# Start-up and tail rescheduling of a fused linear-attention plus quantised-FFN kernel: load order, weight sums on the scalar engine, early projection tiles, last-batch FFN2 accumulation

A Trainium2 kernel in raw Bass, reviewed for correctness before it was run.

## The reference

~~~python
import numpy as np
import jax
import jax.numpy as jnp
def _softmax(x, axis=-1):
    return jax.nn.softmax(x, axis=axis)
def _gelu(x):
    return jax.nn.gelu(x, approximate=True)
def _silu(x):
    return jax.nn.silu(x)
def _sigmoid(x):
    return jax.nn.sigmoid(x)
def _layernorm(x, axis=-1, eps=1e-05):
    m = jnp.mean(x, axis=axis, keepdims=True)
    v = jnp.var(x, axis=axis, keepdims=True)
    return (x - m) / jnp.sqrt(v + eps)
def _scatter_add(tgt, idx, src, axis=0):
    return tgt.at[idx].add(src)
def _segment_sum(src, seg, n):
    return jax.ops.segment_sum(src, seg, n)
kernel_name = 'mk_seq_postln_d1_jaxref_r4_168f1f'
def setup_inputs(seed: int=0):
    np.random.seed(seed)
    _w = jnp.asarray
    def _L0_attn_setup():
        import jax, jax.numpy as jnp
        import numpy as np
        EMBED_DIM = 256
        NUM_HEADS = 16
        HEAD_DIM = EMBED_DIM // NUM_HEADS
        def _kernel_exp(x):
            return jnp.exp(x - jnp.max(x, axis=-1, keepdims=True))
        key = jax.random.key(seed)
        ks = jax.random.split(key, 9)
        s = 1.0 / np.sqrt(EMBED_DIM)
        inp = {'x': jax.random.normal(ks[0], (4, 2048, EMBED_DIM), dtype=jnp.float32)}
        for i, name in enumerate(['q', 'k', 'v', 'o']):
            inp[f'W{name}'] = jax.random.uniform(ks[1 + 2 * i], (EMBED_DIM, EMBED_DIM), jnp.float32, -s, s)
            inp[f'b{name}'] = jax.random.uniform(ks[2 + 2 * i], (EMBED_DIM,), jnp.float32, -s, s)
        return inp
    _L0_attn_in = _L0_attn_setup()
    def _L0_ffn_setup():
        import jax, jax.numpy as jnp
        import numpy as np
        EPS = 1e-05
        def _quantize(W):
            gamma = jnp.mean(jnp.abs(W))
            return jnp.clip(jnp.round(W / (gamma + EPS)), -1.0, 1.0)
        key = jax.random.key(seed)
        k_x, k_w1, k_b1, k_w2, k_b2 = jax.random.split(key, 5)
        n_embd = 256
        d_ff = 4 * n_embd
        B, S = (4, 1024)
        bound1 = 1.0 / np.sqrt(n_embd)
        bound2 = 1.0 / np.sqrt(d_ff)
        x = jax.random.normal(k_x, (B, S, n_embd), dtype=jnp.float32)
        W1 = jax.random.uniform(k_w1, (d_ff, n_embd), jnp.float32, -bound1, bound1)
        b1 = jax.random.uniform(k_b1, (d_ff,), jnp.float32, -bound1, bound1)
        W2 = jax.random.uniform(k_w2, (n_embd, d_ff), jnp.float32, -bound2, bound2)
        b2 = jax.random.uniform(k_b2, (n_embd,), jnp.float32, -bound2, bound2)
        return {'x': x, 'W1': W1, 'b1': b1, 'W2': W2, 'b2': b2}
    _L0_ffn_in = _L0_ffn_setup()
    _d = {'L0_attn_x': _L0_attn_in['x'], 'L0_attn_Wq': _L0_attn_in['Wq'], 'L0_attn_bq': _L0_attn_in['bq'], 'L0_attn_Wk': _L0_attn_in['Wk'], 'L0_attn_bk': _L0_attn_in['bk'], 'L0_attn_Wv': _L0_attn_in['Wv'], 'L0_attn_bv': _L0_attn_in['bv'], 'L0_attn_Wo': _L0_attn_in['Wo'], 'L0_attn_bo': _L0_attn_in['bo'], 'L0_ffn_W1': _L0_ffn_in['W1'], 'L0_ffn_b1': _L0_ffn_in['b1'], 'L0_ffn_W2': _L0_ffn_in['W2'], 'L0_ffn_b2': _L0_ffn_in['b2']}
    _x0 = _d['L0_attn_x']
    _d['L0_attn_x'] = jax.random.normal(jax.random.fold_in(jax.random.key(seed), 1), (16, 512, 256), dtype=_x0.dtype)
    del _x0
    return _d
def reference(L0_attn_x, L0_attn_Wq, L0_attn_bq, L0_attn_Wk, L0_attn_bk, L0_attn_Wv, L0_attn_bv, L0_attn_Wo, L0_attn_bo, L0_ffn_W1, L0_ffn_b1, L0_ffn_W2, L0_ffn_b2):
    def _L0_attn_ref(x, Wq, bq, Wk, bk, Wv, bv, Wo, bo):
        import jax, jax.numpy as jnp
        import numpy as np
        EMBED_DIM = 256
        NUM_HEADS = 16
        HEAD_DIM = EMBED_DIM // NUM_HEADS
        def _kernel_exp(x):
            return jnp.exp(x - jnp.max(x, axis=-1, keepdims=True))
        b, s, e = x.shape
        def proj(W, bias):
            return (x @ W.T + bias).reshape(b, s, NUM_HEADS, HEAD_DIM).transpose(0, 2, 1, 3)
        q = proj(Wq, bq)
        k = proj(Wk, bk)
        v = proj(Wv, bv)
        q_kern = _kernel_exp(q)
        k_kern = _kernel_exp(k)
        kv = jnp.einsum('bhsd,bhse->bhde', k_kern, v)
        k_sum = jnp.sum(k_kern, axis=2)
        denom = jnp.einsum('bhqd,bhd->bhq', q_kern, k_sum) + 1e-06
        y = jnp.einsum('bhqd,bhde->bhqe', q_kern, kv) / denom[..., None]
        y = y.transpose(0, 2, 1, 3).reshape(b, s, e)
        return y @ Wo.T + bo
    def _L0_ffn_ref(x, W1, b1, W2, b2):
        import jax, jax.numpy as jnp
        import numpy as np
        EPS = 1e-05
        def _quantize(W):
            gamma = jnp.mean(jnp.abs(W))
            return jnp.clip(jnp.round(W / (gamma + EPS)), -1.0, 1.0)
        Wq1 = _quantize(W1)
        Wq2 = _quantize(W2)
        h = jax.nn.relu(jnp.einsum('bsd,fd->bsf', x, Wq1) + b1)
        out = jnp.einsum('bsf,df->bsd', h, Wq2) + b2
        return out
    x = L0_attn_x
    x = _layernorm(x + _L0_attn_ref(x, L0_attn_Wq, L0_attn_bq, L0_attn_Wk, L0_attn_bk, L0_attn_Wv, L0_attn_bv, L0_attn_Wo, L0_attn_bo), axis=-1)
    x = _layernorm(x + _L0_ffn_ref(x, L0_ffn_W1, L0_ffn_b1, L0_ffn_W2, L0_ffn_b2), axis=-1)
    return x
_drawn_inputs = setup_inputs
def setup_inputs(seed=0):
    import zlib
    import numpy as np
    out = dict(_drawn_inputs(seed))
    spreads = {}
    factors = {'L0_attn_Wq': 8.0,
     'L0_attn_bq': 24.817,
     'L0_attn_Wk': 8.0,
     'L0_attn_bk': 23.091,
     'L0_attn_Wv': 3.863,
     'L0_attn_bv': 2.863,
     'L0_ffn_b1': 21.866,
     'L0_ffn_b2': 64.0}
    for name, (base, spread) in spreads.items():
        noise = np.random.default_rng([zlib.crc32(name.encode()), seed]).standard_normal(out[name].shape)
        drawn = base * np.exp(spread * noise) if base else spread * noise
        out[name] = jnp.asarray(drawn.astype(out[name].dtype))
    for name, factor in factors.items():
        out[name] = (out[name] * factor).astype(out[name].dtype)
    return out
~~~

## The kernel before

This version passed the check below.

~~~python
from contextlib import ExitStack
import numpy as np
import concourse.bass as bass
from concourse import mybir
F32 = mybir.dt.float32
F32R = mybir.dt.float32r
ALU = mybir.AluOpType
ACT = mybir.ActivationFunctionType
AX_X = mybir.AxisListType.X
P = 128
LN_EPS = 1e-5
Q_EPS = 1e-5
DEN_EPS = 1e-6
def attention_ffn_block(nc, x, x_t, wqk_t, bqk, wv_t, bv, wo_t, bo, w1_t, b1, w2_t, b2, ident_c, mask_c, out):
    NB, S, D = x.shape
    F = w1_t.shape[1]
    HEADS = 16
    HD = D // HEADS
    NJ = S // P
    ND = D // P
    NF = F // P
    NR = 4
    assert NJ == 4 and ND == 2 and NB % 2 == 0 and NB >= 4
    with ExitStack() as ctx:
        def sb(name, shape, dt=F32):
            return ctx.enter_context(nc.sbuf_tensor(name, shape, dt))
        def sem(name):
            return ctx.enter_context(nc.semaphore(name))
        wqk = sb("wqk", [P, ND, 2 * D])
        wv = sb("wv", [P, ND, D])
        wo = sb("wo", [P, ND, D])
        w1 = sb("w1", [P, ND * F])
        w2 = sb("w2", [P, NF * D])
        w1q = sb("w1q", [P, ND * F], F32R)
        w2q = sb("w2q", [P, NF * D], F32R)
        below = sb("below", [P, ND * F])
        bqk_rows = sb("bqk_rows", [P, 2 * D])
        bo_rows = sb("bo_rows", [P, D])
        b2_rows = sb("b2_rows", [P, D])
        bv_col = sb("bv_col", [P, ND])
        b1_col = sb("b1_col", [P, NF])
        ident = sb("ident", [P, P])
        mask = sb("mask", [P, HEADS])
        ones = sb("ones", [P, P])
        minus_half = sb("minus_half", [P, NJ])
        wsum = sb("wsum", [P, 2])
        thr = sb("thr", [P, 2])
        neg_thr = sb("neg_thr", [P, 2])
        xs = [sb(f"xs{p}", [P, NJ, D]) for p in range(2)]
        xt = [sb(f"xt{p}", [P, ND, S]) for p in range(2)]
        x_bo = sb("x_bo", [P, NJ, D])
        qk_pre = sb("qk_pre", [P, 2, 2 * D])
        qk_max = sb("qk_max", [P, 2, 2 * HEADS])
        qk_exp = sb("qk_exp", [P, NJ, 2 * D])
        k_pair = sb("k_pair", [P, 2, D])
        k_tok = sb("k_tok", [P, D])
        gt = sb("gt", [P, ND, D])
        k_sum = sb("k_sum", [P, D])
        qk_sum = sb("qk_sum", [P, NJ, D])
        den = sb("den", [P, NJ, HEADS])
        den_eps = sb("den_eps", [P, NJ, HEADS])
        rden = sb("rden", [P, NJ, HEADS])
        kv_raw = sb("kv_raw", [P, D])
        kv_t = sb("kv_t", [P, D])
        m = sb("m", [P, ND, D])
        q_t = sb("q_t", [P, ND, S])
        r1 = sb("r1", [P, NJ, D])
        st1 = sb("st1", [P, NJ, 6])
        mv1 = sb("mv1", [P, NJ, 2])
        ve1 = sb("ve1", [P, NJ])
        rstd1 = sb("rstd1", [P, NJ])
        shift1 = sb("shift1", [P, NJ])
        x1 = sb("x1", [P, NJ, D])
        x1_b2 = sb("x1_b2", [P, NJ, D])
        x1_hi = sb("x1_hi", [P, ND, S], F32R)
        x1_lo = sb("x1_lo", [P, ND, S], F32R)
        h_full = sb("h_full", [P, NR, S])
        h_hi = sb("h_hi", [P, NF, S], F32R)
        h_lo = sb("h_lo", [P, NF, S], F32R)
        r2 = sb("r2", [P, NJ, D])
        st2 = sb("st2", [P, NJ, 6])
        mv2 = sb("mv2", [P, NJ, 2])
        ve2 = sb("ve2", [P, NJ])
        rstd2 = sb("rstd2", [P, NJ])
        shift2 = sb("shift2", [P, NJ])
        res = [sb(f"res{p}", [P, NJ, D]) for p in range(2)]
        ps = ctx.enter_context(nc.psum_tensor("ps", [P, 8, 512], F32))
        WORK = 0
        MID = 2
        TOK = 4
        TRN = 6
        F1_BANKS = (WORK, WORK + 1, TRN, TRN + 1)
        s_w = {n: sem(f"s_{n}") for n in ("wqk", "bqk", "wv", "ident", "mask", "bv", "bo", "wo", "w1", "w2", "b1", "b2")}
        s_x = [sem(f"s_x{p}") for p in range(2)]
        s_xt = [sem(f"s_xt{p}") for p in range(2)]
        s_out = [sem(f"s_out{p}") for p in range(2)]
        const_set = sem("const_set")
        w_abs = sem("w_abs")
        w_total = sem("w_total")
        w_thr = sem("w_thr")
        w_below = sem("w_below")
        w_quant = sem("w_quant")
        qk_done = sem("qk_done")
        qk_added = sem("qk_added")
        qk_maxed = sem("qk_maxed")
        qk_shift = sem("qk_shift")
        exp_done = sem("exp_done")
        g_done = sem("g_done")
        gt_ready = sem("gt_ready")
        qt_done = sem("qt_done")
        qt_ready = sem("qt_ready")
        k_paired = sem("k_paired")
        k_tok_ready = sem("k_tok_ready")
        ksum_done = sem("ksum_done")
        ksum_ready = sem("ksum_ready")
        q_times_ksum = sem("q_times_ksum")
        den_ready = sem("den_ready")
        q_ready = sem("q_ready")
        kv_done = sem("kv_done")
        kv_biased = sem("kv_biased")
        kv_ready = sem("kv_ready")
        m_done = sem("m_done")
        m_ready = sem("m_ready")
        o_done = sem("o_done")
        xbo_ready = sem("xbo_ready")
        r1_done = sem("r1_done")
        st1_done = sem("st1_done")
        mv1_done = sem("mv1_done")
        ve1_done = sem("ve1_done")
        rstd1_done = sem("rstd1_done")
        shift1_done = sem("shift1_done")
        x1_ready = sem("x1_ready")
        x1b2_ready = sem("x1b2_ready")
        x1t_done = sem("x1t_done")
        x1hi_ready = sem("x1hi_ready")
        x1lo_ready = sem("x1lo_ready")
        f1_done = sem("f1_done")
        h_ready = sem("h_ready")
        hhi_odd = sem("hhi_odd")
        hlo_ready = sem("hlo_ready")
        f2_done = sem("f2_done")
        r2_done = sem("r2_done")
        st2_done = sem("st2_done")
        mv2_done = sem("mv2_done")
        ve2_done = sem("ve2_done")
        rstd2_done = sem("rstd2_done")
        shift2_done = sem("shift2_done")
        res_ready = sem("res_ready")
        def run_slots(eng, slot, peeled=1, last_looped=NB - 2):
            for b in range(peeled):
                slot(b // 2, b % 2)
            with eng.Fori(peeled // 2, last_looped // 2) as k:
                slot(k, 1)
                slot(k + 1, 0)
            for b in range(last_looped + 1, NB):
                slot(b // 2, b % 2)
        block = ctx.enter_context(nc.Block())
        @block.sync
        def _(sp):
            def load(b, k, p):
                sp.dma_start(xt[p][:, :, :], x_t[b].rearrange("(c p) t -> p c t", p=P)).then_inc(s_xt[p], 16)
                sp.dma_start(xs[p][:, :, :], x[b].rearrange("(p j) c -> p j c", j=NJ)).then_inc(s_x[p], 16)
            def weight(name, dst, src):
                sp.dma_start(dst, src).then_inc(s_w[name], 16)
            weight("wqk", wqk[:, :, :], wqk_t.rearrange("(c p) n -> p c n", p=P))
            load(0, 0, 0)
            weight("bqk", bqk_rows[:, :], bqk.to_broadcast([P, 2 * D]))
            weight("w1", w1[:, :].rearrange("p (c n) -> p c n", c=ND), w1_t.rearrange("(c p) n -> p c n", p=P))
            weight("w2", w2[:, :].rearrange("p (c n) -> p c n", c=NF), w2_t.rearrange("(c p) n -> p c n", p=P))
            weight("ident", ident[:, :], ident_c)
            weight("mask", mask[:, :], mask_c)
            weight("bv", bv_col[:, :], bv)
            weight("wv", wv[:, :, :], wv_t.rearrange("(c p) n -> p c n", p=P))
            weight("bo", bo_rows[:, :], bo.to_broadcast([P, D]))
            weight("wo", wo[:, :, :], wo_t.rearrange("(c p) n -> p c n", p=P))
            weight("b1", b1_col[:, :], b1)
            weight("b2", b2_rows[:, :], b2.to_broadcast([P, D]))
            load(1, 0, 1)
            def store(m, k, p):
                sp.wait_ge(res_ready, NJ * m + NJ)
                sp.dma_start(out[m].rearrange("(p j) c -> p j c", j=NJ), res[p][:, :, :]).then_inc(s_out[p], 16)
            def slot(k, p):
                b = 2 * k + p
                looped = not isinstance(b, int)
                if looped or b + 2 < NB:
                    sp.wait_ge(g_done, b + 1)
                    sp.wait_ge(xbo_ready, b + 1)
                    sp.wait_ge(qk_done, NJ * b + NJ)
                    load(b + 2, k + 1, p)
                if looped or b > 0:
                    store(b - 1, k - 1 + p, 1 - p)
            run_slots(sp, slot, last_looped=NB - 4)
            store(NB - 1, NB // 2 - 1, 1)
            for p in range(2):
                sp.wait_ge(s_out[p], 16 * (NB // 2))
        @block.tensor
        def _(pe):
            def mm(dst, lhs, rhs, start, stop):
                return nc.tensor.matmul(dst, lhs, rhs, start=start, stop=stop)
            def qk_tile(n, kn, pn, j):
                bank = ps[:, WORK + j % 2, :]
                if j >= 2:
                    pe.wait_ge(qk_added, NJ * n + j - 1)
                for c in range(ND):
                    last = mm(bank, xt[pn][:, c, j * P:(j + 1) * P], wqk[:, c, :], c == 0, c == ND - 1)
                last.then_inc(qk_done, 1)
            def k_total(n, first):
                pe.wait_ge(k_tok_ready, n + 1)
                if first:
                    pe.wait_ge(const_set, 2)
                mm(ps[:, MID + 1, 0:D], ones[:, :], k_tok[:, :], True, True).then_inc(ksum_done, 1)
            def g_and_k_total(n, kn, pn, first):
                if not first:
                    pe.wait_ge(r1_done, 2 * n)
                pe.wait_ge(exp_done, NJ * n + NJ)
                pe.wait_ge(s_x[pn], 16 * (kn + 1))
                for c in range(ND):
                    for j in range(NJ):
                        last = mm(ps[:, MID, c * D:(c + 1) * D], xs[pn][:, j, c * P:(c + 1) * P],
                                  qk_exp[:, j, D:2 * D], j == 0, j == NJ - 1)
                    if c == 0:
                        k_total(n, first)
                last.then_inc(g_done, 1)
            def kv_product(n):
                pe.wait_ge(ksum_ready, n + 1)
                pe.wait_ge(gt_ready, n + 1)
                for h in range(ND):
                    for c in range(ND):
                        last = mm(ps[:, MID + 1, h * P:(h + 1) * P], wv[:, c, h * P:(h + 1) * P],
                                  gt[:, c, h * P:(h + 1) * P], c == 0, c == ND - 1)
                last.then_inc(kv_done, 1)
            def m_product(n):
                pe.wait_ge(kv_ready, n + 1)
                for h in range(ND):
                    last = mm(ps[:, MID, h * D:(h + 1) * D], kv_t[:, h * P:(h + 1) * P], wo[:, h, :], True, True)
                last.then_inc(m_done, 1)
            def q_transpose(n, free):
                if not free:
                    pe.wait_ge(r2_done, 2 * n - 2)
                pe.wait_ge(q_ready, n + 1)
                for c in range(ND):
                    for j in range(NJ):
                        last = nc.tensor.transpose(ps[:, TOK + c, j * P:(j + 1) * P],
                                                   qk_exp[:, j, c * P:(c + 1) * P], ident[:, :])
                    last.then_inc(qt_done, 1)
            def ffn1(b, chunks):
                for f in chunks:
                    if f >= NR:
                        pe.wait_ge(h_ready, NF * b + f - NR + 1)
                    for c in range(ND):
                        for part in (x1_hi, x1_lo):
                            last = mm(ps[:, F1_BANKS[f % NR], :], w1q[:, c * F + f * P:c * F + (f + 1) * P],
                                      part[:, c, :], c == 0 and part is x1_hi, c == ND - 1 and part is x1_lo)
                    last.then_inc(f1_done, 1)
            def ffn2(m):
                pe.wait_ge(hlo_ready, NF * m + NF)
                for j in range(NJ):
                    for f in range(NF):
                        for part in (h_hi, h_lo):
                            last = mm(ps[:, TOK + j // 2, (j % 2) * D:(j % 2 + 1) * D],
                                      part[:, f, j * P:(j + 1) * P], w2q[:, f * D:(f + 1) * D],
                                      f == 0 and part is h_hi, f == NF - 1 and part is h_lo)
                    if j % 2 == 1:
                        last.then_inc(f2_done, 1)
            def slot(k, p):
                b = 2 * k + p
                is_int = isinstance(b, int)
                first, final = is_int and b == 0, is_int and b == NB - 1
                n, kn, pn = b + 1, k + p, 1 - p
                if not final:
                    pe.wait_ge(s_xt[pn], 16 * (kn + 1))
                    if not first:
                        pe.wait_ge(h_ready, NF * b - 2)
                    qk_tile(n, kn, pn, 0)
                    qk_tile(n, kn, pn, 1)
                if first:
                    pe.wait_ge(s_w["wo"], 16)
                    m_product(0)
                    pe.wait_ge(s_w["ident"], 16)
                    q_transpose(0, True)
                pe.wait_ge(m_ready, b + 1)
                pe.wait_ge(kv_biased, ND * b + ND)
                pe.wait_ge(qt_ready, ND * b + ND)
                for j in range(NJ):
                    for c in range(ND):
                        last = mm(ps[:, MID + j // 2, (j % 2) * D:(j % 2 + 1) * D],
                                  q_t[:, c, j * P:(j + 1) * P], m[:, c, :], c == 0, c == ND - 1)
                    if j % 2 == 1:
                        last.then_inc(o_done, 1)
                if not final:
                    qk_tile(n, kn, pn, 2)
                    qk_tile(n, kn, pn, 3)
                if not first:
                    ffn2(b - 1)
                pe.wait_ge(x1_ready, NJ * b + NJ)
                if not first:
                    pe.wait_ge(h_ready, NF * b)
                for c in range(ND):
                    for j in range(NJ):
                        last = nc.tensor.transpose(ps[:, TRN + c, j * P:(j + 1) * P],
                                                   x1[:, j, c * P:(c + 1) * P], ident[:, :])
                    last.then_inc(x1t_done, 1)
                if not final:
                    g_and_k_total(n, kn, pn, False)
                if first:
                    pe.wait_ge(w_quant, 1)
                pe.wait_ge(x1lo_ready, ND * b + ND)
                if not final:
                    pe.wait_ge(qk_added, NJ * n + NJ)
                ffn1(b, range(4))
                if not final:
                    kv_product(n)
                ffn1(b, range(4, 6))
                if not final:
                    m_product(n)
                    q_transpose(n, first)
                ffn1(b, range(6, NF))
            pe.wait_ge(s_w["wqk"], 16)
            pe.wait_ge(s_xt[0], 16)
            for j in range(NJ):
                qk_tile(0, 0, 0, j)
            g_and_k_total(0, 0, 0, True)
            pe.wait_ge(s_w["wv"], 16)
            kv_product(0)
            pe.wait_ge(w_abs, 2)
            pe.wait_ge(qk_added, NJ)
            mm(ps[:, WORK, 0:2], ones[:, :], wsum[:, :], True, True).then_inc(w_total, 1)
            pe.wait_ge(w_thr, 1)
            run_slots(pe, slot)
            ffn2(NB - 1)
        @block.scalar
        def _(act):
            def exp_tile(n, j):
                act.wait_ge(qk_shift, NJ * n + j + 1)
                nc.scalar.activation(qk_exp[:, j, :], qk_pre[:, j % 2, :], ACT.Exp).then_inc(exp_done, 1)
            def m_and_qt(n, first):
                act.wait_ge(m_done, n + 1)
                if not first:
                    act.wait_ge(o_done, 2 * n)
                nc.scalar.copy(m[:, :, :], ps[:, MID, :].rearrange("p (c d) -> p c d", c=ND)).then_inc(m_ready, 1)
                for c in range(ND):
                    act.wait_ge(qt_done, ND * n + c + 1)
                    nc.scalar.copy(q_t[:, c, :], ps[:, TOK + c, :]).then_inc(qt_ready, 1)
            def k_sum_out(n, first):
                act.wait_ge(ksum_done, n + 1)
                if not first:
                    act.wait_ge(kv_biased, ND * n)
                nc.scalar.copy(k_sum[:, :], ps[:, MID + 1, 0:D]).then_inc(ksum_ready, 1)
            def gt_out(n, first):
                act.wait_ge(g_done, n + 1)
                if not first:
                    act.wait_ge(kv_done, n)
                nc.scalar.copy(gt[:, :, :], ps[:, MID, :].rearrange("p (c d) -> p c d", c=ND)).then_inc(gt_ready, 1)
            def normalise(dst, r, rstd, shift, ready):
                for j in range(NJ):
                    nc.scalar.activation(dst[:, j, :], r[:, j, :], ACT.Identity, scale=rstd[:, j:j + 1],
                                         bias=shift[:, j:j + 1]).then_inc(ready, 1)
            def normalise2(mb, km, pm, early):
                act.wait_ge(shift2_done, mb + 1)
                if not early:
                    act.wait_ge(s_out[pm], 16 * km)
                normalise(res[pm], r2, rstd2, shift2, res_ready)
            def hidden(b, first, chunks):
                for f in chunks:
                    act.wait_ge(f1_done, NF * b + f + 1)
                    if not first or f >= NR:
                        act.wait_ge(hlo_ready, NF * b + f - NR + 1)
                    bank, bias = ps[:, F1_BANKS[f % NR], :], b1_col[:, f:f + 1]
                    if f % 2 == 0:
                        nc.scalar.activation(h_hi[:, f, :], bank, ACT.Relu, bias=bias)
                    nc.scalar.activation(h_full[:, f % NR, :], bank, ACT.Relu, bias=bias).then_inc(h_ready, 1)
            def slot(k, p):
                b = 2 * k + p
                is_int = isinstance(b, int)
                first, final = is_int and b == 0, is_int and b == NB - 1
                n = b + 1
                if first:
                    m_and_qt(0, True)
                if not final:
                    act.wait_ge(g_done, n)
                    act.wait_ge(qt_done, ND * n)
                    act.wait_ge(k_paired, n)
                    for j in range(3):
                        exp_tile(n, j)
                act.wait_ge(shift1_done, b + 1)
                if not first:
                    act.wait_ge(x1t_done, ND * b)
                    act.wait_ge(x1b2_ready, b)
                normalise(x1, r1, rstd1, shift1, x1_ready)
                if not final:
                    exp_tile(n, 3)
                if not first:
                    act.wait_ge(f1_done, NF * b)
                for c in range(ND):
                    act.wait_ge(x1t_done, ND * b + c + 1)
                    nc.scalar.copy(x1_hi[:, c, :], ps[:, TRN + c, :]).then_inc(x1hi_ready, 1)
                if not final:
                    k_sum_out(n, False)
                    gt_out(n, False)
                if first:
                    act.wait_ge(s_w["b1"], 16)
                else:
                    act.wait_ge(f2_done, 2 * b)
                hidden(b, first, range(2))
                if not first:
                    normalise2(b - 1, k - 1 + p, 1 - p, is_int and b <= 2)
                hidden(b, first, range(2, 6))
                if not final:
                    m_and_qt(n, False)
                hidden(b, first, range(6, NF))
            for j in range(NJ):
                exp_tile(0, j)
            k_sum_out(0, True)
            gt_out(0, True)
            run_slots(act, slot, peeled=3)
            normalise2(NB - 1, NB // 2 - 1, 1, False)
        @block.vector
        def _(dve):
            def qk_add(n, j, first=False):
                dve.wait_ge(qk_done, NJ * n + j + 1)
                if not first or j >= 2:
                    dve.wait_ge(exp_done, NJ * n + j - 1)
                nc.vector.tensor_tensor(qk_pre[:, j % 2, :], ps[:, WORK + j % 2, :], bqk_rows[:, :],
                                        ALU.add).then_inc(qk_added, 1)
            def qk_top(n, j):
                heads = qk_pre[:, j % 2, :].rearrange("p (h e) -> p h e", e=HD)
                dve.wait_ge(qk_added, NJ * n + j + 1)
                nc.vector.tensor_reduce(qk_max[:, j % 2, :], heads, AX_X, ALU.max).then_inc(qk_maxed, 1)
            def qk_less_top(n, j):
                heads = qk_pre[:, j % 2, :].rearrange("p (h e) -> p h e", e=HD)
                dve.wait_ge(qk_maxed, NJ * n + j + 1)
                nc.vector.tensor_tensor(heads, heads, qk_max[:, j % 2, :].unsqueeze(2).to_broadcast([P, 2 * HEADS, HD]),
                                        ALU.subtract).then_inc(qk_shift, 1)
            def q_normalise(n):
                q = qk_exp[:, :, 0:D]
                dve.wait_ge(exp_done, NJ * n + NJ)
                dve.wait_ge(ksum_ready, n + 1)
                nc.vector.tensor_tensor(qk_sum[:, :, :], q, k_sum[:, :].unsqueeze(1).to_broadcast([P, NJ, D]),
                                        ALU.mult).then_inc(q_times_ksum, 1)
                dve.wait_ge(q_times_ksum, n + 1)
                nc.vector.tensor_reduce(den[:, :, :].rearrange("p j h -> p (j h)"),
                                        qk_sum[:, :, :].rearrange("p j (h e) -> p (j h) e", e=HD), AX_X,
                                        ALU.add).then_inc(den_ready, 1)
                dve.wait_ge(den_ready, 3 * n + 1)
                nc.vector.tensor_scalar(den_eps[:, :, :], den[:, :, :], DEN_EPS, None, ALU.add).then_inc(den_ready, 1)
                dve.wait_ge(den_ready, 3 * n + 2)
                nc.vector.reciprocal(rden[:, :, :], den_eps[:, :, :]).then_inc(den_ready, 1)
                dve.wait_ge(den_ready, 3 * n + 3)
                for j in range(NJ):
                    q_heads = q[:, j, :].rearrange("p (h e) -> p h e", e=HD)
                    last = nc.vector.tensor_tensor(q_heads, q_heads,
                                                   rden[:, j, :].unsqueeze(2).to_broadcast([P, HEADS, HD]), ALU.mult)
                last.then_inc(q_ready, 1)
            def kv_finish(n, first):
                dve.wait_ge(kv_done, n + 1)
                for h in range(ND):
                    d = slice(h * P, (h + 1) * P)
                    nc.vector.scalar_tensor_tensor(kv_raw[:, d], k_sum[:, d], bv_col[:, h:h + 1], ps[:, MID + 1, d],
                                                   ALU.mult, ALU.add).then_inc(kv_biased, 1)
                if not first:
                    dve.wait_ge(m_done, n)
                dve.wait_ge(kv_biased, ND * n + ND)
                nc.vector.tensor_tensor(kv_t[:, :].rearrange("p (h e) -> p h e", e=HD),
                                        kv_raw[:, :].rearrange("p (h e) -> p h e", e=HD),
                                        mask[:, :].unsqueeze(2).to_broadcast([P, HEADS, HD]),
                                        ALU.mult).then_inc(kv_ready, 1)
            def row_stats(r, st, st_done):
                for j in range(NJ):
                    nc.vector.bn_stats(st[:, j, :], r[:, j, :]).then_inc(st_done, 1)
            def row_moments(st, mv, ve, mv_done, ve_done, b):
                for j in range(NJ):
                    nc.vector.bn_aggr(mv[:, j, :], st[:, j, :]).then_inc(mv_done, 1)
                dve.wait_ge(mv_done, NJ * b + NJ)
                nc.vector.tensor_scalar(ve[:, :], mv[:, :, 1], LN_EPS, None, ALU.add).then_inc(ve_done, 1)
            def h_low(b, chunks):
                for f in chunks:
                    dve.wait_ge(h_ready, NF * b + f + 1)
                    if f % 2 == 1:
                        nc.vector.tensor_copy(h_hi[:, f, :], h_full[:, f % NR, :]).then_inc(hhi_odd, 1)
                        dve.wait_ge(hhi_odd, NF // 2 * b + f // 2 + 1)
                    nc.vector.tensor_tensor(h_lo[:, f, :], h_full[:, f % NR, :], h_hi[:, f, :].bitcast(F32),
                                            ALU.subtract).then_inc(hlo_ready, 1)
            def residual2(m):
                dve.wait_ge(x1b2_ready, m + 1)
                if not isinstance(m, int) or m > 0:
                    dve.wait_ge(res_ready, NJ * m)
                for t in range(2):
                    dve.wait_ge(f2_done, 2 * m + t + 1)
                    nc.vector.tensor_tensor(r2[:, 2 * t:2 * t + 2, :].rearrange("p j c -> p (j c)"), ps[:, TOK + t, :],
                                            x1_b2[:, 2 * t:2 * t + 2, :].rearrange("p j c -> p (j c)"),
                                            ALU.add).then_inc(r2_done, 1)
                dve.wait_ge(r2_done, 2 * m + 2)
                row_stats(r2, st2, st2_done)
            def shift(mv, rstd, sh, rstd_done, sh_done, b):
                dve.wait_ge(rstd_done, b + 1)
                nc.vector.scalar_tensor_tensor(sh[:, :], mv[:, :, 0], -1.0, rstd[:, :], ALU.mult,
                                               ALU.mult).then_inc(sh_done, 1)
            def slot(k, p):
                b = 2 * k + p
                is_int = isinstance(b, int)
                first, final = is_int and b == 0, is_int and b == NB - 1
                n = b + 1
                if not final:
                    qk_add(n, 0)
                    qk_add(n, 1)
                    qk_top(n, 0)
                    qk_top(n, 1)
                    qk_less_top(n, 0)
                    qk_less_top(n, 1)
                dve.wait_ge(xbo_ready, b + 1)
                if not first:
                    dve.wait_ge(x1_ready, NJ * b)
                for t in range(2):
                    dve.wait_ge(o_done, 2 * b + t + 1)
                    nc.vector.tensor_tensor(r1[:, 2 * t:2 * t + 2, :].rearrange("p j c -> p (j c)"), ps[:, MID + t, :],
                                            x_bo[:, 2 * t:2 * t + 2, :].rearrange("p j c -> p (j c)"),
                                            ALU.add).then_inc(r1_done, 1)
                dve.wait_ge(r1_done, 2 * b + 2)
                row_stats(r1, st1, st1_done)
                dve.wait_ge(st1_done, NJ * b + NJ)
                if not final:
                    qk_add(n, 2)
                row_moments(st1, mv1, ve1, mv1_done, ve1_done, b)
                if not final:
                    qk_top(n, 2)
                    qk_add(n, 3)
                    qk_less_top(n, 2)
                    shift(mv1, rstd1, shift1, rstd1_done, shift1_done, b)
                    qk_top(n, 3)
                    qk_less_top(n, 3)
                else:
                    shift(mv1, rstd1, shift1, rstd1_done, shift1_done, b)
                if first:
                    quantise(0, w1, w1q)
                else:
                    residual2(b - 1)
                    dve.wait_ge(st2_done, NJ * b)
                if not first:
                    dve.wait_ge(f1_done, NF * b)
                for c in range(ND):
                    dve.wait_ge(x1hi_ready, ND * b + c + 1)
                    nc.vector.tensor_tensor(x1_lo[:, c, :], ps[:, TRN + c, :], x1_hi[:, c, :].bitcast(F32),
                                            ALU.subtract).then_inc(x1lo_ready, 1)
                if not first:
                    row_moments(st2, mv2, ve2, mv2_done, ve2_done, b - 1)
                if not final:
                    q_normalise(n)
                if first:
                    quantise(1, w2, w2q)
                else:
                    shift(mv2, rstd2, shift2, rstd2_done, shift2_done, b - 1)
                    dve.wait_ge(f2_done, 2 * b)
                if not final:
                    kv_finish(n, False)
                h_low(b, range(NF))
            def weight_sums():
                for i, w in enumerate((w1, w2)):
                    dve.wait_ge(s_w["w1" if i == 0 else "w2"], 16)
                    nc.vector.tensor_reduce(wsum[:, i:i + 1], w[:, :], AX_X, ALU.add,
                                            apply_absolute_value=True).then_inc(w_abs, 1)
            def thresholds():
                dve.wait_ge(w_total, 1)
                nc.vector.tensor_scalar(thr[:, :], ps[:, WORK, 0:2], 1.0 / (D * F), Q_EPS,
                                        ALU.mult, ALU.add).then_inc(w_thr, 1)
                dve.wait_ge(w_thr, 1)
                nc.vector.tensor_scalar(neg_thr[:, :], thr[:, :], -0.5, None, ALU.mult).then_inc(w_thr, 1)
                dve.wait_ge(w_thr, 2)
                nc.vector.tensor_scalar(thr[:, :], thr[:, :], 0.5, None, ALU.mult).then_inc(w_thr, 1)
            def quantise(i, w, wq):
                if i == 0:
                    dve.wait_ge(w_thr, 3)
                else:
                    dve.wait_ge(w_quant, i)
                nc.vector.tensor_scalar(below[:, :], w[:, :], neg_thr[:, i:i + 1], None,
                                        ALU.is_lt).then_inc(w_below, 1)
                dve.wait_ge(w_below, i + 1)
                nc.vector.scalar_tensor_tensor(wq[:, :], w[:, :], thr[:, i:i + 1], below[:, :],
                                               ALU.is_gt, ALU.subtract).then_inc(w_quant, 1)
            dve.wait_ge(s_w["bqk"], 16)
            for j in range(NJ):
                qk_add(0, j, first=True)
                qk_top(0, j)
                qk_less_top(0, j)
            weight_sums()
            q_normalise(0)
            dve.wait_ge(s_w["bv"], 16)
            dve.wait_ge(s_w["mask"], 16)
            kv_finish(0, True)
            thresholds()
            run_slots(dve, slot)
            residual2(NB - 1)
            dve.wait_ge(st2_done, NJ * NB)
            row_moments(st2, mv2, ve2, mv2_done, ve2_done, NB - 1)
            shift(mv2, rstd2, shift2, rstd2_done, shift2_done, NB - 1)
        @block.gpsimd
        def _(pool):
            def xbo(n, kn, pn, first):
                pool.wait_ge(s_x[pn], 16 * (kn + 1))
                if first:
                    pool.wait_ge(s_w["bo"], 16)
                else:
                    pool.wait_ge(r1_done, 2 * n)
                nc.gpsimd.tensor_tensor(x_bo[:, :, :], xs[pn][:, :, :], bo_rows[:, :].unsqueeze(1).to_broadcast([P, NJ, D]),
                                        ALU.add).then_inc(xbo_ready, 1)
            def k_over_tiles(n, first):
                pool.wait_ge(exp_done, NJ * n + NJ)
                nc.gpsimd.tensor_tensor(k_pair[:, :, :], qk_exp[:, 0:2, D:2 * D], qk_exp[:, 2:4, D:2 * D],
                                        ALU.add).then_inc(k_paired, 1)
                pool.wait_ge(k_paired, n + 1)
                if not first:
                    pool.wait_ge(ksum_done, n)
                nc.gpsimd.tensor_tensor(k_tok[:, :], k_pair[:, 0, :], k_pair[:, 1, :], ALU.add).then_inc(k_tok_ready, 1)
            def rstd(b, ve, r, ve_done, r_done):
                pool.wait_ge(ve_done, b + 1)
                nc.gpsimd.tensor_tensor(r[:, :], ve[:, :], minus_half[:, :], ALU.pow).then_inc(r_done, 1)
            def slot(k, p):
                b = 2 * k + p
                is_int = isinstance(b, int)
                first, final = is_int and b == 0, is_int and b == NB - 1
                rstd(b, ve1, rstd1, ve1_done, rstd1_done)
                if not final:
                    k_over_tiles(b + 1, False)
                if not first:
                    rstd(b - 1, ve2, rstd2, ve2_done, rstd2_done)
                pool.wait_ge(x1_ready, NJ * b + NJ)
                if first:
                    pool.wait_ge(s_w["b2"], 16)
                else:
                    pool.wait_ge(r2_done, 2 * b)
                nc.gpsimd.tensor_tensor(x1_b2[:, :, :], x1[:, :, :], b2_rows[:, :].unsqueeze(1).to_broadcast([P, NJ, D]),
                                        ALU.add).then_inc(x1b2_ready, 1)
                if not final:
                    xbo(b + 1, k + p, 1 - p, False)
            nc.gpsimd.memset(ones[:, :], 1.0).then_inc(const_set, 1)
            nc.gpsimd.memset(minus_half[:, :], -0.5).then_inc(const_set, 1)
            k_over_tiles(0, True)
            xbo(0, 0, 0, True)
            pool.wait_ge(const_set, 2)
            run_slots(pool, slot)
            rstd(NB - 1, ve2, rstd2, ve2_done, rstd2_done)
def kernel(**inputs):
    import concourse.bacc as bacc
    from concourse.bass_utils import run_bass_kernel_spmd
    a = {n: np.asarray(v) for n, v in inputs.items()}
    x = a["L0_attn_x"]
    nb, s, d = x.shape
    f = a["L0_ffn_b1"].shape[0]
    nj = s // P
    row = lambda v: v.reshape(1, -1)
    heads_of = np.arange(P)[:, None] // (d // 16) == np.arange(P // (d // 16))[None, :]
    arrays = {
        "x": x,
        "x_t": x.reshape(nb, P, nj, d).transpose(0, 3, 2, 1).reshape(nb, d, s),
        "wqk_t": np.concatenate([a["L0_attn_Wq"].T, a["L0_attn_Wk"].T], axis=1),
        "bqk": row(np.concatenate([a["L0_attn_bq"], a["L0_attn_bk"]])),
        "wv_t": a["L0_attn_Wv"].T,
        "bv": a["L0_attn_bv"].reshape(d // P, P).T,
        "wo_t": a["L0_attn_Wo"].T,
        "bo": row(a["L0_attn_bo"]),
        "w1_t": a["L0_ffn_W1"].T,
        "b1": a["L0_ffn_b1"].reshape(f // P, P).T,
        "w2_t": a["L0_ffn_W2"].T,
        "b2": row(a["L0_ffn_b2"]),
        "ident_c": np.eye(P, dtype=np.float32),
        "mask_c": np.tile(heads_of, (1, d // P)).astype(np.float32),
    }
    arrays = {n: np.ascontiguousarray(v) for n, v in arrays.items()}
    nc = bacc.Bacc("TRN2", target_bir_lowering=False, num_devices=1)
    aps = [nc.dram_tensor(n, v.shape, mybir.dt.from_np(v.dtype), kind="ExternalInput").ap() for n, v in arrays.items()]
    out = nc.dram_tensor("out", (nb, s, d), F32, kind="ExternalOutput").ap()
    attention_ffn_block(nc, *aps, out)
    r = run_bass_kernel_spmd(nc, [arrays], core_ids=[0])
    return r.results[0]["out"]
~~~

## The change

The change shortens the head and tail of the pipeline without altering the steady-state loop. At the head, batch 1's transposed input is loaded early so that its first two projection tiles run in the prologue. The absolute weight sums move to the scalar engine as an `Abs` activation with `accum_out`, and thresholding and quantisation are threaded into slot 0. At the tail, the last slot transposes `x1` before the final FFN2 tile, and the last FFN2 accumulates chunk by chunk into four separate PSUM banks as `h_lo` arrives.

~~~diff
--- before.py
+++ after.py
@@ -156,27 +156,30 @@
                 slot(b // 2, b % 2)
         block = ctx.enter_context(nc.Block())
         @block.sync
         def _(sp):
-            def load(b, k, p):
+            def load_xt(b, p):
                 sp.dma_start(xt[p][:, :, :], x_t[b].rearrange("(c p) t -> p c t", p=P)).then_inc(s_xt[p], 16)
+            def load_x(b, p):
                 sp.dma_start(xs[p][:, :, :], x[b].rearrange("(p j) c -> p j c", j=NJ)).then_inc(s_x[p], 16)
             def weight(name, dst, src):
                 sp.dma_start(dst, src).then_inc(s_w[name], 16)
             weight("wqk", wqk[:, :, :], wqk_t.rearrange("(c p) n -> p c n", p=P))
-            load(0, 0, 0)
+            load_xt(0, 0)
             weight("bqk", bqk_rows[:, :], bqk.to_broadcast([P, 2 * D]))
+            load_xt(1, 1)
+            load_x(0, 0)
+            weight("wv", wv[:, :, :], wv_t.rearrange("(c p) n -> p c n", p=P))
+            weight("bv", bv_col[:, :], bv)
+            weight("mask", mask[:, :], mask_c)
             weight("w1", w1[:, :].rearrange("p (c n) -> p c n", c=ND), w1_t.rearrange("(c p) n -> p c n", p=P))
             weight("w2", w2[:, :].rearrange("p (c n) -> p c n", c=NF), w2_t.rearrange("(c p) n -> p c n", p=P))
-            weight("ident", ident[:, :], ident_c)
-            weight("mask", mask[:, :], mask_c)
-            weight("bv", bv_col[:, :], bv)
-            weight("wv", wv[:, :, :], wv_t.rearrange("(c p) n -> p c n", p=P))
             weight("bo", bo_rows[:, :], bo.to_broadcast([P, D]))
             weight("wo", wo[:, :, :], wo_t.rearrange("(c p) n -> p c n", p=P))
+            weight("ident", ident[:, :], ident_c)
+            load_x(1, 1)
             weight("b1", b1_col[:, :], b1)
             weight("b2", b2_rows[:, :], b2.to_broadcast([P, D]))
-            load(1, 0, 1)
             def store(m, k, p):
                 sp.wait_ge(res_ready, NJ * m + NJ)
                 sp.dma_start(out[m].rearrange("(p j) c -> p j c", j=NJ), res[p][:, :, :]).then_inc(s_out[p], 16)
             def slot(k, p):
@@ -185,9 +188,10 @@
                 if looped or b + 2 < NB:
                     sp.wait_ge(g_done, b + 1)
                     sp.wait_ge(xbo_ready, b + 1)
                     sp.wait_ge(qk_done, NJ * b + NJ)
-                    load(b + 2, k + 1, p)
+                    load_xt(b + 2, p)
+                    load_x(b + 2, p)
                 if looped or b > 0:
                     store(b - 1, k - 1 + p, 1 - p)
             run_slots(sp, slot, last_looped=NB - 4)
             store(NB - 1, NB // 2 - 1, 1)
@@ -251,34 +255,50 @@
                         for part in (x1_hi, x1_lo):
                             last = mm(ps[:, F1_BANKS[f % NR], :], w1q[:, c * F + f * P:c * F + (f + 1) * P],
                                       part[:, c, :], c == 0 and part is x1_hi, c == ND - 1 and part is x1_lo)
                     last.then_inc(f1_done, 1)
-            def ffn2(m):
+            def ffn2_part(dst, j, f, begin, end):
+                for part in (h_hi, h_lo):
+                    last = mm(dst, part[:, f, j * P:(j + 1) * P], w2q[:, f * D:(f + 1) * D],
+                              begin and part is h_hi, end and part is h_lo)
+                return last
+            def ffn2(m, tiles):
+                pe.wait_ge(hlo_ready, NF * m + NF)
+                for j in tiles:
+                    for f in range(NF):
+                        last = ffn2_part(ps[:, TOK + j // 2, (j % 2) * D:(j % 2 + 1) * D], j, f, f == 0, f == NF - 1)
+                    if j % 2 == 1:
+                        last.then_inc(f2_done, 1)
+            def ffn2_last(m):
+                pe.wait_ge(r1_done, 2 * m + 2)
+                pe.wait_ge(r2_done, 2 * m)
+                for f in range(NF - 2):
+                    pe.wait_ge(hlo_ready, NF * m + f + 1)
+                    for j in range(NJ):
+                        ffn2_part(ps[:, MID + j, 0:D], j, f, f == 0, False)
                 pe.wait_ge(hlo_ready, NF * m + NF)
                 for j in range(NJ):
-                    for f in range(NF):
-                        for part in (h_hi, h_lo):
-                            last = mm(ps[:, TOK + j // 2, (j % 2) * D:(j % 2 + 1) * D],
-                                      part[:, f, j * P:(j + 1) * P], w2q[:, f * D:(f + 1) * D],
-                                      f == 0 and part is h_hi, f == NF - 1 and part is h_lo)
+                    for f in (NF - 2, NF - 1):
+                        last = ffn2_part(ps[:, MID + j, 0:D], j, f, False, f == NF - 1)
                     if j % 2 == 1:
                         last.then_inc(f2_done, 1)
             def slot(k, p):
                 b = 2 * k + p
                 is_int = isinstance(b, int)
                 first, final = is_int and b == 0, is_int and b == NB - 1
                 n, kn, pn = b + 1, k + p, 1 - p
-                if not final:
+                if not final and not first:
                     pe.wait_ge(s_xt[pn], 16 * (kn + 1))
-                    if not first:
-                        pe.wait_ge(h_ready, NF * b - 2)
+                    pe.wait_ge(h_ready, NF * b - 2)
                     qk_tile(n, kn, pn, 0)
                     qk_tile(n, kn, pn, 1)
                 if first:
                     pe.wait_ge(s_w["wo"], 16)
                     m_product(0)
                     pe.wait_ge(s_w["ident"], 16)
                     q_transpose(0, True)
+                    pe.wait_ge(w_abs, 2)
+                    mm(ps[:, TRN, 0:2], ones[:, :], wsum[:, :], True, True).then_inc(w_total, 1)
                 pe.wait_ge(m_ready, b + 1)
                 pe.wait_ge(kv_biased, ND * b + ND)
                 pe.wait_ge(qt_ready, ND * b + ND)
                 for j in range(NJ):
@@ -289,18 +309,24 @@
                         last.then_inc(o_done, 1)
                 if not final:
                     qk_tile(n, kn, pn, 2)
                     qk_tile(n, kn, pn, 3)
-                if not first:
-                    ffn2(b - 1)
+                if final:
+                    ffn2(b - 1, range(NJ - 1))
+                elif not first:
+                    ffn2(b - 1, range(NJ))
                 pe.wait_ge(x1_ready, NJ * b + NJ)
-                if not first:
+                if first:
+                    pe.wait_ge(w_thr, 1)
+                else:
                     pe.wait_ge(h_ready, NF * b)
                 for c in range(ND):
                     for j in range(NJ):
                         last = nc.tensor.transpose(ps[:, TRN + c, j * P:(j + 1) * P],
                                                    x1[:, j, c * P:(c + 1) * P], ident[:, :])
                     last.then_inc(x1t_done, 1)
+                if final:
+                    ffn2(b - 1, range(NJ - 1, NJ))
                 if not final:
                     g_and_k_total(n, kn, pn, False)
                 if first:
                     pe.wait_ge(w_quant, 1)
@@ -318,17 +344,18 @@
             pe.wait_ge(s_w["wqk"], 16)
             pe.wait_ge(s_xt[0], 16)
             for j in range(NJ):
                 qk_tile(0, 0, 0, j)
+            pe.wait_ge(s_xt[1], 16)
+            pe.wait_ge(qk_added, NJ - 1)
+            qk_tile(1, 0, 1, 0)
+            pe.wait_ge(qk_added, NJ)
+            qk_tile(1, 0, 1, 1)
             g_and_k_total(0, 0, 0, True)
             pe.wait_ge(s_w["wv"], 16)
             kv_product(0)
-            pe.wait_ge(w_abs, 2)
-            pe.wait_ge(qk_added, NJ)
-            mm(ps[:, WORK, 0:2], ones[:, :], wsum[:, :], True, True).then_inc(w_total, 1)
-            pe.wait_ge(w_thr, 1)
             run_slots(pe, slot)
-            ffn2(NB - 1)
+            ffn2_last(NB - 1)
         @block.scalar
         def _(act):
             def exp_tile(n, j):
                 act.wait_ge(qk_shift, NJ * n + j + 1)
@@ -411,8 +438,11 @@
             for j in range(NJ):
                 exp_tile(0, j)
             k_sum_out(0, True)
             gt_out(0, True)
+            for i, w in enumerate((w1, w2)):
+                act.wait_ge(s_w["w1" if i == 0 else "w2"], 16)
+                nc.scalar.activation(below[:, :], w[:, :], ACT.Abs, accum_out=wsum[:, i:i + 1]).then_inc(w_abs, 1)
             run_slots(act, slot, peeled=3)
             normalise2(NB - 1, NB // 2 - 1, 1, False)
         @block.vector
         def _(dve):
@@ -483,15 +513,25 @@
             def residual2(m):
                 dve.wait_ge(x1b2_ready, m + 1)
                 if not isinstance(m, int) or m > 0:
                     dve.wait_ge(res_ready, NJ * m)
+                last = isinstance(m, int) and m == NB - 1
                 for t in range(2):
+                    tiles = slice(2 * t, 2 * t + 2)
+                    f2 = ps[:, TOK + t, :].rearrange("p (j c) -> p j c", j=2)
+                    if last:
+                        f2 = ps[:, MID + 2 * t:MID + 2 * t + 2, 0:D]
                     dve.wait_ge(f2_done, 2 * m + t + 1)
-                    nc.vector.tensor_tensor(r2[:, 2 * t:2 * t + 2, :].rearrange("p j c -> p (j c)"), ps[:, TOK + t, :],
-                                            x1_b2[:, 2 * t:2 * t + 2, :].rearrange("p j c -> p (j c)"),
-                                            ALU.add).then_inc(r2_done, 1)
+                    nc.vector.tensor_tensor(r2[:, tiles, :], f2, x1_b2[:, tiles, :], ALU.add).then_inc(r2_done, 1)
                 dve.wait_ge(r2_done, 2 * m + 2)
                 row_stats(r2, st2, st2_done)
+            def x1_low(b):
+                if not isinstance(b, int) or b > 0:
+                    dve.wait_ge(f1_done, NF * b)
+                for c in range(ND):
+                    dve.wait_ge(x1hi_ready, ND * b + c + 1)
+                    nc.vector.tensor_tensor(x1_lo[:, c, :], ps[:, TRN + c, :], x1_hi[:, c, :].bitcast(F32),
+                                            ALU.subtract).then_inc(x1lo_ready, 1)
             def shift(mv, rstd, sh, rstd_done, sh_done, b):
                 dve.wait_ge(rstd_done, b + 1)
                 nc.vector.scalar_tensor_tensor(sh[:, :], mv[:, :, 0], -1.0, rstd[:, :], ALU.mult,
                                                ALU.mult).then_inc(sh_done, 1)
@@ -506,8 +546,11 @@
                     qk_top(n, 0)
                     qk_top(n, 1)
                     qk_less_top(n, 0)
                     qk_less_top(n, 1)
+                if first:
+                    thresholds()
+                    quantise(0, w1, w1q)
                 dve.wait_ge(xbo_ready, b + 1)
                 if not first:
                     dve.wait_ge(x1_ready, NJ * b)
                 for t in range(2):
@@ -529,39 +572,32 @@
                     qk_top(n, 3)
                     qk_less_top(n, 3)
                 else:
                     shift(mv1, rstd1, shift1, rstd1_done, shift1_done, b)
-                if first:
-                    quantise(0, w1, w1q)
+                if final:
+                    x1_low(b)
+                    residual2(b - 1)
+                    dve.wait_ge(st2_done, NJ * b)
+                elif first:
+                    x1_low(b)
+                    quantise(1, w2, w2q)
                 else:
                     residual2(b - 1)
                     dve.wait_ge(st2_done, NJ * b)
-                if not first:
-                    dve.wait_ge(f1_done, NF * b)
-                for c in range(ND):
-                    dve.wait_ge(x1hi_ready, ND * b + c + 1)
-                    nc.vector.tensor_tensor(x1_lo[:, c, :], ps[:, TRN + c, :], x1_hi[:, c, :].bitcast(F32),
-                                            ALU.subtract).then_inc(x1lo_ready, 1)
+                    x1_low(b)
                 if not first:
                     row_moments(st2, mv2, ve2, mv2_done, ve2_done, b - 1)
                 if not final:
                     q_normalise(n)
-                if first:
-                    quantise(1, w2, w2q)
-                else:
+                if not first:
                     shift(mv2, rstd2, shift2, rstd2_done, shift2_done, b - 1)
                     dve.wait_ge(f2_done, 2 * b)
                 if not final:
                     kv_finish(n, False)
                 h_low(b, range(NF))
-            def weight_sums():
-                for i, w in enumerate((w1, w2)):
-                    dve.wait_ge(s_w["w1" if i == 0 else "w2"], 16)
-                    nc.vector.tensor_reduce(wsum[:, i:i + 1], w[:, :], AX_X, ALU.add,
-                                            apply_absolute_value=True).then_inc(w_abs, 1)
             def thresholds():
                 dve.wait_ge(w_total, 1)
-                nc.vector.tensor_scalar(thr[:, :], ps[:, WORK, 0:2], 1.0 / (D * F), Q_EPS,
+                nc.vector.tensor_scalar(thr[:, :], ps[:, TRN, 0:2], 1.0 / (D * F), Q_EPS,
                                         ALU.mult, ALU.add).then_inc(w_thr, 1)
                 dve.wait_ge(w_thr, 1)
                 nc.vector.tensor_scalar(neg_thr[:, :], thr[:, :], -0.5, None, ALU.mult).then_inc(w_thr, 1)
                 dve.wait_ge(w_thr, 2)
@@ -580,14 +616,12 @@
             for j in range(NJ):
                 qk_add(0, j, first=True)
                 qk_top(0, j)
                 qk_less_top(0, j)
-            weight_sums()
             q_normalise(0)
             dve.wait_ge(s_w["bv"], 16)
             dve.wait_ge(s_w["mask"], 16)
             kv_finish(0, True)
-            thresholds()
             run_slots(dve, slot)
             residual2(NB - 1)
             dve.wait_ge(st2_done, NJ * NB)
             row_moments(st2, mv2, ve2, mv2_done, ve2_done, NB - 1)
~~~

## The check

The check is the build for the chip, then a run in the instruction-level simulator with its race detector on. The run must end, and the outputs must be finite and agree with the reference within bounds. The ways it can end:

A. it passes
B. a data race: two accesses to the same memory (SBUF, PSUM or DRAM) that nothing orders, a PSUM bank conflict among them
C. a semaphore race: a wait that different increments can meet, or an increment or clear that is not ordered with a wait and can change what the wait sees
D. deadlock or hang: instructions wait on each other for ever, whether the build finds the cycle, the simulator stops, or the run times out
E. NaN or inf turns up in an output or on the way
F. wrong values: finite, but they differ from the reference by more than the check allows
G. a read of memory that was never written or still holds another tile's data, or an access out of bounds
H. the build refuses the kernel: no space, an operand or instruction that the hardware rules do not allow, or a check of the builder such as low-precision accumulation
I. the chip stops the program with an error

## The review, before the run

**Early projection tiles.** `qk_tile(1, 0, 1, 0)` overwrites bank WORK, last holding tile 2 of batch 0. `pe.wait_ge(qk_added, NJ - 1)` means tiles 0 to 2 have been read. Tile 1 waits for 4. `s_xt[1]` is awaited first. `qk_done` still rises in tile order (5, 6), and slot 0 skips these two tiles. On VectorE, `qk_add(1, 0)` needs `exp_done` 3, which is available. Safe.

**Input reloads.** `s_xt[1]` and `s_x[1]` each still get one increment of 16 per load. Batch 3's reload waits for `g_done` 2, `xbo_ready` 2 and `qk_done` 8. Safe.

**Weight sum in bank TRN.** TRN is unused before slot 0. `ones` is covered by the `const_set` wait in `k_total`. VectorE reads the bank in `thresholds`, and PE waits `pe.wait_ge(w_thr, 1)` before the `x1` transposes overwrite it. VectorE dropped its own waits on the `w1` and `w2` loads, but ACT → `w_abs` → PE → `w_total` orders them. The older code already depends on such chains: PE reads `x1_hi` after waiting only for `x1lo_ready`.

**Slot 0 deadlock.**
- VectorE reaches `thresholds` after `qk_add(1, 0)` and `qk_add(1, 1)`, both fed by the prologue.
- `w_total` needs `q_ready` 1 and `w_abs` 2, and neither depends on slot 0 of VectorE.
- `x1_low(0)` needs `x1hi_ready`, so ACT must pass `exp_tile(1, 3)`. Its `qk_shift` 8 is issued earlier on VectorE.
- `quantise(1)` precedes `h_low(0)`, so `w2q` is ready before any FFN2. No cycle.

**Final slot.** PE runs FFN2 tiles 0 to 2, the transposes, then tile 3. `x1_low(b)` needs only `f1_done` and `x1hi_ready`, not `f2_done` 2b. ACT waits for `f2_done` 2b after the `x1_hi` copies, and PE issues tile 3 without needing more from ACT. Tile 3's start clears written-bits in TOK+1, not tile 2's finished data. No cycle.

**`ffn2_last`.** Four groups are open in banks 2 to 5, one per bank, so no start flag clears another group's bits. `r1_done` 2m+2 frees banks 2 and 3, and `r2_done` 2m frees banks 4 and 5. Each of the first `NF - 2` chunks waits for `NF * m + f + 1` and the last two for `NF * m + NF`, and `h_lo` completion implies `h_hi` on both even and odd paths. The first `f2_done` follows j=1, so VectorE reads banks 2 and 3 while PE finishes 4 and 5. Its `[P, 2, 256]` view spans two banks, which the Trainium skill's advanced-details page permits for trn2. Shapes match `r2[:, tiles, :]`. `m == NB - 1` is evaluated only for a Python integer.

**Numerics.** The mean divisor is unchanged. A new summation order moves the threshold by rounding only, so a flipped ternary weight is unlikely. `accum_out` must replace rather than add to unwritten `wsum`; that is taken as its ordinary meaning. `Abs` and `accum_out` are new to this kernel. The Trainium skill's ScalarE page lists abs in every table set.

**Least trusted place.** Both `nc.scalar.activation(below[:, :], w[:, :], ACT.Abs, ...)` calls write all of `below`, with no wait by ACT on `w_abs` between them. Nothing reads that output, and ACT is a strict FIFO. The kernel already relies on in-order ACT completion: the even `h_hi` write carries no increment and is published by the next `h_full` activation. A detector that demands a completion wait even for write after write on one engine would object, and the older code is careful about reuse on one engine (`dve.wait_ge(w_quant, i)`). VectorE's later write to `below` is ordered through `w_total`.

No SBUF tensor was added, and all counts close for NB = 16.

A 0.68, B 0.17, C 0.02, D 0.03, E 0.01, F 0.03, G 0.02, H 0.03, I 0.01

Forecast: A

## The result

The version failed with a data race.

~~~text
RaceCondition: Single-core race (core 0)
WRITE(below) without proper synchronization with prior op WRITE(below) which is Activation instruction #7, but this WRITE is only synchronized with Activation instructions through #4.
Prior Instruction I-962 : ACT Activation wait:S[s_w1]>=16 out=[dt.float32@below_set:[[2048, 128], [1, 2048]], dt.float32@wsum_set:[[2, 128], [1, 1]]] in=[dt.float32@w1_set:[[2048, 128], [1, 2048]], 0, 1, 0] func=ActivationFunctionType.Abs  update:S[w_abs]++1
Current Instruction I-964 : ACT Activation wait:S[s_w2]>=16 out=[dt.float32@below_set:[[2048, 128], [1, 2048]], dt.float32@wsum_set+1:[[2, 128], [1, 1]]] in=[dt.float32@w2_set:[[2048, 128], [1, 2048]], 0, 1, 0] func=ActivationFunctionType.Abs  update:S[w_abs]++1
~~~

## The repair

A later version passed the same check. Against the failing version:

~~~diff
--- before.py
+++ after.py
@@ -439,9 +439,9 @@
                 exp_tile(0, j)
             k_sum_out(0, True)
             gt_out(0, True)
-            for i, w in enumerate((w1, w2)):
-                act.wait_ge(s_w["w1" if i == 0 else "w2"], 16)
-                nc.scalar.activation(below[:, :], w[:, :], ACT.Abs, accum_out=wsum[:, i:i + 1]).then_inc(w_abs, 1)
+            for i, (name, w, scratch) in enumerate((("w1", w1, w1q), ("w2", w2, w2q))):
+                act.wait_ge(s_w[name], 16)
+                nc.scalar.activation(scratch[:, :], w[:, :], ACT.Abs, accum_out=wsum[:, i:i + 1]).then_inc(w_abs, 1)
             run_slots(act, slot, peeled=3)
             normalise2(NB - 1, NB // 2 - 1, 1, False)
         @block.vector
~~~

## Why

**The fault.** The change adds this loop to the scalar engine's prologue:

`nc.scalar.activation(below[:, :], w[:, :], ACT.Abs, accum_out=wsum[:, i:i + 1]).then_inc(w_abs, 1)`

Both trips write the whole of `below`. The only wait the loop puts in front of each is for a weight load, `act.wait_ge(s_w["w1" if i == 0 else "w2"], 16)`. Nothing makes the second `Abs` wait until the first has completed. The two `accum_out` columns of `wsum` are distinct, so only the throw-away elementwise output overlaps.

**The numbers in the message.** Counted from one, the scalar engine's activations and copies before `run_slots` are:
- #1 to #4: the four `exp_tile(0, j)`.
- #5: `k_sum_out(0, True)`.
- #6: `gt_out(0, True)`.
- #7: the `Abs` over `w1`.
- #8: the `Abs` over `w2`.

The tool names the prior write as #7, the one waiting on `S[s_w1]`. The current instruction waits on `S[s_w2]`, so it is #8.

The engine's proof of its own completions reaches #4 for this reason. `g_and_k_total` on PE waits `exp_done` at `NJ * n + NJ`, which is 4, before it raises `ksum_done` and `g_done`. The scalar engine waits on both in `k_sum_out` and `gt_out`. No later wait in that stream up to #8 depends on #5, #6 or #7, since the `s_w` semaphores are raised only by loads. Hence "only synchronized with Activation instructions through #4".

Issue order on one engine did not count as ordering between the two writes. The kernel before the change agrees with that: where its scalar engine rewrites a buffer, a wait comes first that leads back to the earlier write. `h_full`, for example, is rewritten only after `act.wait_ge(hlo_ready, NF * b + f - NR + 1)`. VectorE raises that count after waiting on `h_ready`.

**The repair.** The lines that matter are the new pairing `(("w1", w1, w1q), ("w2", w2, w2q))` and the destination `scratch[:, :]`. The two `Abs` outputs now go to different tensors, so no byte is written by both. That removes the conflict itself; it does not hide it from the detector.

Sizes fit: `w1q` is `[P, ND * F]` and `w2q` is `[P, NF * D]`, both 2048 columns. Both are free at that time. `quantise` overwrites them on VectorE only after `thresholds`, which waits for `w_total`, and PE raises that after `pe.wait_ge(w_abs, 2)`. PE reads `w1q` only after `w_quant`.

Carrying the semaphore name in the tuple instead of the conditional expression changes nothing in the waits. The rest of the large change stays as it was, and the repaired version passed, so the other rescheduling was not at fault under this check.

**Another repair.** `act.wait_ge(w_abs, 1)` before the second activation should also order the pair, at the price of a stall on the engine. Not run.

**Not settled.** The evidence shows no values from the failing version, because the run stopped at the race.

## On a chip

By the code, no harm is visible: nothing reads the `Abs` output in `below`, the `wsum` columns are distinct, and VectorE's rewrite of `below` is ordered behind both activations through `w_abs` and `w_total`. Whether two such writes can land out of order on the chip is shown nowhere; either order would leave the result the same.

## The review in hindsight

The review named the exact place as least trusted and described the overlap, yet gave B only 0.17 and forecast A.

The step that went wrong is the inference drawn from "The kernel already relies on in-order ACT completion: the even `h_hi` write carries no increment and is published by the next `h_full` activation." That case shows only that an increment on a later instruction covers earlier ones for whoever waits on it. VectorE does wait, on `h_ready`. In the new loop nobody waits between the two writes, so there is no such cover.

A closer comparison was at hand: how the passing code rewrites a buffer on one engine. `h_full`, `x1_hi`, `k_sum` and `m` are each rewritten behind a wait that leads back to the earlier write, and the review itself quoted `dve.wait_ge(w_quant, i)`. Nothing on the scalar engine of the version before the change was an unwaited overwrite.

"ACT is a strict FIFO" was also taken to settle completion. The Trainium skill's VectorE page reports, on trn2, a ScalarE accumulator output read stale by the next op's `scale` operand without a semaphore. That is a read after a write, but it shows that queue order does not make one op's output land before the next op begins.

## What to carry to other kernels

When work moves to another engine and its unwanted output goes to a scratch tensor, treat that scratch as a real buffer: two back-to-back writes to it on one engine raised a race here although nothing read the data. Give each instruction its own dead destination, as the passing repair did with tensors that are overwritten later anyway, and check that the later writer waits for these instructions. A precedent in which a later increment publishes an earlier write to a waiting engine does not license an overwrite on the same engine with no wait between. To see what a write is ordered against, number the engine's instructions and trace which of them its waits lead back to.
